# A change to a kernel

A Trainium2 kernel in raw Bass. Each change is traced through the code before it is run; then its result is given, and at the end why.

## The inputs

From the reference program:

~~~python
kernel_name = 'mk_adj_preln_d2_adj_128_8f1b4a'
~~~

The reference program's inputs, by name, type and shape:

~~~text
x: float32 [16, 1024, 128]
adj: float32 [1024, 1024]
L0_gnn_weight: float32 [128, 128]
L0_gnn_bias: float32 [128]
L1_gnn_w3_w: float32 [128, 256]
L1_gnn_w3_b: float32 [128]
L1_gnn_u3_w: float32 [128, 128]
L1_gnn_u3_b: float32 [128]
L1_gnn_w4_w: float32 [128, 256]
L1_gnn_w4_b: float32 [128]
L1_gnn_w5_w: float32 [128, 256]
L1_gnn_w5_b: float32 [128]
L1_gnn_u5_w: float32 [128, 128]
L1_gnn_u5_b: float32 [128]
~~~

## The kernel

This version passes the check below. Parts that the changes do not touch are left out, as marked.

~~~python
import concourse.bass as bass
from concourse import mybir
from contextlib import ExitStack
def gnn_kernel(nc, x, adj, w0, b0, w3, b3, u3, c3, w4, b4, w5, b5, u5, c5, out):
    F32 = mybir.dt.float32
    F16 = mybir.dt.float16
    I32 = mybir.dt.int32
    ACT = mybir.ActivationFunctionType
    ALU = mybir.AluOpType
    BATCHES, NODES, D = x.shape
    P = 128
    BLOCKS = NODES // P
    HALF = NODES // 2
    HB = BLOCKS // 2
    GROUPS = BATCHES // 4
    STEPS = 5
    END = STEPS - 1
# ... lines 18 to 21 left out
    STEP_ORDER = (K_A0, K_S1, K_S2, K_A1, K_S3, K_B1, K_S4)
# ... lines 23 to 27 left out
    PLACE = {K_A0: 0, K_A1: 1, K_B1: 3, K_S2: 4, K_S4: 5, K_S3: 6, K_S1: 7}
    QUARTERS = (0, 3, 2, 1)
    POS = {0: 0, 3: 1, 2: 2, 1: 3}
    SIDES = (slice(0, 4, 3), slice(1, 3))
# ... lines 32 to 37 left out
    NEWTON_STEPS = 3
    MOMENT_OPS = 6 + 4 * NEWTON_STEPS
# ... lines 40 to 45 left out
    with ctx:
# ... lines 47 to 52 left out
        def sem(name):
            return ctx.enter_context(nc.semaphore(name))
# ... lines 55 to 98 left out
        END_PARTS = ((slice(0, 2), slice(2, 4)), (slice(0, 8, 4), slice(2, 8, 5)))
        xr = [sb(f"xr{k}", [P, 2 * BLOCKS, D])[:, :, :] for k in range(3)]
        xr.append(area[:, 3, :, :].rearrange("p q n -> p (q n)").rearrange("p (b d) -> p b d", d=D))
        ysc = sb("ysc", [P, 2 * BLOCKS, D])
# ... lines 103 to 116 left out
        rstd = two("rstd", [P, 2 * BLOCKS])
        var_eps = two("var_eps", [P, 2 * BLOCKS])
        newton = two("newton", [P, 2 * BLOCKS])
        shift = two("shift", [P, 2 * BLOCKS])
# ... lines 121 to 126 left out
        END_BANK = {0: ps_u[0], 3: ps_u[1], 2: ps_u[2], 1: ps_a}
# ... lines 128 to 156 left out
        turned_hi = [sem(f"turned_hi{k}") for k in range(KS)]
        turned_lo = [sem(f"turned_lo{k}") for k in range(KS)]
        end_hi_in = [sem(f"end_hi_in{k}") for k in range(2)]
        end_lo_in = [sem(f"end_lo_in{k}") for k in range(2)]
        first_in = [[sem(f"first_in{s}{k}") for k in range(2)] for s in range(2)]
        prod_done = sem("prod_done")
        r_done = sem("r_done")
        z_done = sem("z_done")
        v_done = sem("v_done")
        l0_done = sem("l0_done")
        end_done = sem("end_done")
        minus_done = sem("minus_done")
        last_hi_in = [sem(f"last_hi_in{q}") for q in range(4)]
        last_lo_in = [sem(f"last_lo_in{q}") for q in range(4)]
        last_part_done = sem("last_part_done")
        kept_done = sem("kept_done")
        moved_done = sem("moved_done")
        last_h_done = sem("last_h_done")
        evac_done = sem("evac_done")
        m_hi_done = sem("m_hi_done")
        h16_hi_done = sem("h16_hi_done")
        s16_hi_done = sem("s16_hi_done")
        r_ready = sem("r_ready")
        z_ready = sem("z_ready")
        rh_hi_done = sem("rh_hi_done")
# ... lines 182 to 187 stand in the diff
        s_done = sem("s_done")
        s16_lo_done = sem("s16_lo_done")
        rh_done = sem("rh_done")
        rh_lo_done = sem("rh_lo_done")
        diff_done = sem("diff_done")
        zdiff_done = sem("zdiff_done")
        h_ready = sem("h_ready")
        x1_ready = sem("x1_ready")
        out_lo_ready = sem("out_lo_ready")
        out_ready = sem("out_ready")
        stats_done = [sem(f"stats_done{layer}") for layer in range(2)]
        n_sum_done = [sem(f"n_sum_done{layer}") for layer in range(2)]
        n_lo_done = [sem(f"n_lo_done{layer}") for layer in range(2)]
        h_first_done = sem("h_first_done")
        x_biased = [sem(f"x_biased{k}") for k in range(2)]
        moment_asked = sem("moment_asked")
        moment_op = [sem(f"moment_op{layer}") for layer in range(2)]
        def quarter(t, q):
            return t[:, HB * q:HB * (q + 1), :]
        def flat(t):
            return t.rearrange("p b d -> p (b d)")
        def rows(t, b0_, k0):
            return t[:, b0_:b0_ + HB, :].rearrange("p b (q k) -> p b q k", k=BLOCKS)[:, :, :, k0:k0 + HB]
        A11, A12 = rows(adj_in, 0, 0), rows(adj_in, 0, HB)
        A21, A22 = rows(adj_in, HB, 0), rows(adj_in, HB, HB)
# ... lines 213 to 243 left out
        def n_layer(p, slot):
            return 2 * p + slot
# ... lines 246 to 265 left out
        def moments(e, p, layer, slot):
            n, op = n_layer(p, slot), moment_op[layer]
            c = MOMENT_OPS * n
            st, v, t, r, g = stats[slot], var_eps[slot], newton[slot], rstd[slot], gap[slot]
# ... lines 270 to 273 left out
            e.tensor_tensor(mean[slot][:, :], st[:, :, 1], st[:, :, 4], op=ALU.add)
            e.tensor_tensor(g[:, :], st[:, :, 1], st[:, :, 4], op=ALU.subtract)
            e.tensor_tensor(v[:, :], st[:, :, 2], st[:, :, 5], op=ALU.add).then_inc(op, 1)
# ... lines 277 to 279 left out
            e.tensor_scalar(v[:, :], v[:, :], 1.0 / D, EPS, ALU.mult, ALU.add).then_inc(op, 1)
# ... lines 281 to 283 left out
            e.tensor_tensor(v[:, :], v[:, :], g[:, :], op=ALU.add).then_inc(op, 1)
            wait_apart(4)
            e.tensor_scalar(r[:, :].bitcast(I32), v[:, :].bitcast(I32), -0.5, RSQRT_GUESS, ALU.mult, ALU.add)
            e.tensor_scalar(g[:, :], v[:, :], 0.5, None, ALU.mult).then_inc(op, 1)
            for k in range(NEWTON_STEPS):
# ... lines 289 to 294 left out
                e.tensor_scalar(t[:, :], t[:, :], -last_by, 1.5 * last_by, ALU.mult, ALU.add).then_inc(op, 1)
                e.wait_ge(op, c + 4 * k + 8)
                e.tensor_tensor(r[:, :], r[:, :], t[:, :], op=ALU.mult).then_inc(op, 1)
            e.wait_ge(op, c + MOMENT_OPS - 1)
            e.tensor_tensor(shift[slot][:, :], mean[slot][:, :], r[:, :], op=ALU.mult).then_inc(op, 1)
        def opening_moments(dve, slot):
            n, op = n_layer(0, slot), moment_op[1]
            c = MOMENT_OPS * n
            st, v, t, r, m = stats[slot], var_eps[slot], newton[slot], rstd[slot], mean[slot]
            dve.wait_ge(stats_done[1], n + 1)
            dve.tensor_tensor(t[:, :], st[:, :, 1], st[:, :, 4], op=ALU.subtract)
            dve.tensor_tensor(v[:, :], st[:, :, 2], st[:, :, 5], op=ALU.add)
            dve.tensor_tensor(m[:, :], st[:, :, 1], st[:, :, 4], op=ALU.add).then_inc(op, 1)
            dve.wait_ge(op, c + 1)
            dve.tensor_scalar(v[:, :], v[:, :], 1.0 / D, EPS, ALU.mult, ALU.add)
# ... lines 310 to 312 left out
            dve.tensor_tensor(v[:, :], v[:, :], t[:, :], op=ALU.add).then_inc(op, 1)
            dve.wait_ge(op, c + 3)
            dve.tensor_scalar(r[:, :].bitcast(I32), v[:, :].bitcast(I32), -0.5, RSQRT_GUESS, ALU.mult, ALU.add
                              ).then_inc(op, 1)
            for k in range(NEWTON_STEPS):
# ... lines 318 to 324 left out
                dve.scalar_tensor_tensor(out=r[:, :], in0=t[:, :], scalar=1.5 * last_by, in1=r[:, :], op0=ALU.add,
                                         op1=ALU.mult).then_inc(op, 1)
            dve.wait_ge(op, c + OPENING_OPS - 1)
            dve.scalar_tensor_tensor(out=shift[slot][:, :], in0=m[:, :], scalar=-0.5, in1=r[:, :], op0=ALU.mult,
                                     op1=ALU.mult).then_inc(op, MOMENT_OPS - OPENING_OPS + 1)
        def n_place_free(e, p, layer, slot, part):
            ks = ((K_A0, K_A1), (K_B1,), (K_S1, K_S2), (K_S3, K_S4))[part]
            if layer == 0 and slot == 1 and p > 0:
                e.wait_ge(prod_done, max(made(g_layer(p, 0), k, LAYER_ORDER) for k in ks))
            elif layer == 0 and p > 1:
                e.wait_ge(prod_done, KS * (g_step(p - 1, 0, 0) + 1))
                e.wait_ge(out_ready, 4 * (p - 1))
            elif layer == 0 and p > 0:
# ... lines 338 to 340 left out
            elif layer == 1 and slot == 0 and p > 0:
                e.wait_ge(prod_done, max(made(g_layer(p, 1), k, LAYER_ORDER) for k in ks))
            elif layer == 1 and slot == 1 and p > 0:
                e.wait_ge(prod_done, max(made(g_step(p - 1, END, 1), k) for k in ks))
            elif layer == 1 and slot == 1:
# ... lines 346 to 348 left out
        def _(sp):
            def batches(p, slot):
                return slice(4 * p + 2 * slot, 4 * p + 2 * slot + 2)
            def load_x(p, slot):
                n = n_layer(p, slot)
# ... lines 354 to 357 left out
                sp.dma_start(xr[n % 4].rearrange("p (n b) d -> p n (b d)", n=2),
                             x_dram[:, batches(p, slot), :]).then_inc(x_loaded[n % 4], 16)
            def store(p, slot):
                n = n_layer(p, slot)
                sp.wait_ge(out_ready, 2 * n + 2)
                sp.dma_start(out_dram[:, batches(p, slot), :],
                             xr[n % 4].rearrange("p (n b) d -> p n (b d)", n=2)
# ... lines 365 to 405 left out
            def turn_first(p, slot):
                n = n_layer(p, slot)
# ... lines 408 to 411 left out
                for q in range(4):
                    for done, source, dest in ((n_hi_done[1], ny_hi if in_ny(p, slot) else nx_hi, h16_hi[slot]),
                                               (n_lo_done[1], ny_lo if in_ny(p, slot) else nx_lo, h16_lo[slot])):
# ... lines 415 to 421 left out
            def layer(p, slot):
                if p == 0 and slot == 1:
                    turn_first(0, 0)
                elif slot == 1:
                    turn_end(p - 1, 0)
            def step(p, t, slot):
# ... lines 428 to 444 left out
                elif t == END:
                    turn(p, t - 1, 1, g)
                elif slot == 1:
                    turn(p, t, 0, g)
                elif t > 0:
                    turn(p, t - 1, 1, g)
            all_rounds(layer, step)
            n = n_layer(GROUPS - 1, 0)
            for k, batch in enumerate((1, 0)):
                sp.wait_ge(out_ready, 2 * n + 1 + k)
                sp.dma_start(out_dram[:, BATCHES - 4 + batch, :], xr[n % 4][:, BLOCKS * batch:BLOCKS * (batch + 1), :
                                                                            ].rearrange("p b d -> p (b d)")
                             ).then_inc(stored[n % 4], 16)
            n = n_layer(GROUPS - 1, 1)
            for q in QUARTERS:
                sp.wait_ge(out_ready, 2 * n + 1 + POS[q])
                sp.dma_start(out_dram[:, BATCHES - 2 + q // 2, (q % 2) * HB * D:(q % 2 + 1) * HB * D],
                             flat(quarter(xr[n % 4], q))).then_inc(stored[n % 4], 16)
# ... lines 463 to 465 left out
        def _(pool):
# ... lines 467 to 471 left out
            def scale_weights():
# ... lines 473 to 475 left out
                nc.gpsimd.tensor_scalar(w_max[:, 0:3], w_max[:, 0:3], m_inv[:, :], 1.0, ALU.mult, ALU.mult
                                        ).then_inc(w_op, 1)
                pool.wait_ge(w_op, 1)
                nc.gpsimd.tensor_scalar(w_max[:, 1:2], w_max[:, 1:2], w_max[:, 0:1], None, ALU.max)
                nc.gpsimd.tensor_scalar(w_max[:, 2:3], w_max[:, 2:3], w_max[:, 4:5], None, ALU.max
                                        ).then_inc(w_op, 1)
                pool.wait_ge(w_op, 2)
                nc.gpsimd.tensor_scalar(w_max[:, 1:2], w_max[:, 1:2], w_max[:, 3:4], None, ALU.max).then_inc(w_op, 1)
                pool.wait_ge(w_op, 3)
                nc.gpsimd.tensor_scalar(w_exp[:, :], w_max[:, 1:3].bitcast(I32), 1.0 / EXP_UNIT, LEAST_EXP,
                                        ALU.mult, ALU.max).then_inc(w_op, 1)
                pool.wait_ge(w_op, 4)
                nc.gpsimd.tensor_scalar(w_scale[:, :].bitcast(I32), w_exp[:, :], -EXP_UNIT,
                                        (254 + TOP_EXP) * EXP_UNIT, ALU.mult, ALU.add)
                nc.gpsimd.tensor_scalar(w_inv[:, :].bitcast(I32), w_exp[:, :], EXP_UNIT, -TOP_EXP * EXP_UNIT,
                                        ALU.mult, ALU.add).then_inc(w_op, 1)
                pool.wait_ge(w_op, 5)
                for w, by, also in ((WZR, GATES, m_inv[:, :]), (WR, GATES, m_inv[:, :]), (WV, CAND, m_inv[:, :]),
                                    (UZR, GATES, 1.0 / SCALE16), (UV, CAND, 1.0 / SCALE16)):
                    last = nc.gpsimd.tensor_scalar(w_raw[:, w, :], w_raw[:, w, :], w_scale[:, by:by + 1], also,
                                                   ALU.mult, ALU.mult)
                last.then_inc(w_scaled, 1)
            def bias_x(p, slot):
                n = n_layer(p, slot)
                pool.wait_ge(b0_in, 16)
# ... lines 501 to 511 stand in the diff
                for slot in range(2):
                    moments(pool, p, 0, slot)
                for slot in range(2):
                    bias_x(p, slot)
                for slot in range(2):
                    moments(pool, p, 1, slot)
        @block.tensor
        def _(pe):
            pe.wait_ge(ident_done, 2)
            def transpose_rows(k, js=range(HB)):
                for j in js:
                    unit = HB * T_RANK[k] + j
                    if k in T_SUMMED:
                        pe.wait_ge(t_sum_done, T_SUMMED[k])
                    else:
                        pe.wait_ge(adj_in_done[j + (HB if k in (K_Y12, K_S4) else 0)], 16)
                    if unit >= len(ps_adj):
                        pe.wait_ge(t_hi_done, unit - len(ps_adj) + 1)
                        pe.wait_ge(t_lo_done, unit - len(ps_adj) + 1)
                    for i in range(HB):
                        last = nc.tensor.transpose(ps_adj[unit % len(ps_adj)][:, i * P:(i + 1) * P],
                                                   T_ROWS[k][:, j, :, i], ident[:, :])
                    last.then_inc(adjT_done, 1)
            def transpose_weights():
                pe.wait_ge(w_scaled, 1)
                pe.wait_ge(t_lo_done, HB * (T_RANK[K_S1] + 1))
                pe.wait_ge(m_lo_done, 3)
                for k in range(1, 6):
                    last = nc.tensor.transpose((ps_v[1], ps_c)[k // 5][:, (k - 1) % 4 * D:((k - 1) % 4 + 1) * D],
                                               w_raw[:, k, :], ident[:, :])
                last.then_inc(wT_done, 1)
            def block_product(k, a_hi, a_lo, js=range(HB)):
                opens, o = k in OPENS, P_BANK[k]
                for j in js:
                    for n, (a, b) in enumerate(((a_hi, t_hi), (a_hi, t_lo), (a_lo, t_hi))):
                        last = nc.tensor.matmul(o[:, :], a[:, PLACE[k], j, :], b[:, k, j, :],
                                                start=(opens and j == 0 and n == 0), stop=(j == HB - 1 and n == 2),
                                                skip_group_check=not opens)
                if js[-1] == HB - 1:
                    last.then_inc(prod_done, 1)
            def bank_free(g, k):
                if g == 2 and k in (K_A0, K_A1):
                    pe.wait_ge(m_lo_done, 4 * g - (1 if k == K_A0 else 0))
                elif k == K_A0 and g > 0:
                    pe.wait_ge(m_lo_done, 4 * (g - 1) + 1 + POS[2])
                elif k == K_S1 and g > 0:
                    pe.wait_ge(c_done, 3 * g)
                elif k == K_S2:
                    pe.wait_ge(evac_done, 3 * g + 1)
                elif k == K_S3:
                    pe.wait_ge(evac_done, 3 * g + 2)
                elif k == K_B1:
                    pe.wait_ge(evac_done, 3 * g + 3)
                elif k == K_S4:
                    pe.wait_ge(c_done, 3 * g + 2)
            def direct_product(g, q):
# ... lines 568 to 570 left out
                elif g == 1:
                    pe.wait_ge(m_lo_done, DIRECT_RANK[q] + 2)
                batch = q // 2
                for half, k in enumerate(DIRECT[DIRECT_RANK[q]][1:]):
# ... lines 575 to 577 left out
                    pe.wait_ge(n_lo_done[0], 4 * g + 2 * batch + 2)
                    for j in range(HB):
                        for n, (a, b) in enumerate(((ny_hi, 0), (ny_hi, 1), (ny_lo, 0))):
                            last = nc.tensor.matmul(o[:, :], a[:, 4 * g + q - q % 2 + half, j, :],
                                                    t_block(b, k)[:, j, :], start=(half == 0 and j == 0 and n == 0),
                                                    stop=(half == 1 and j == HB - 1 and n == 2))
                last.then_inc(prod_done, KS - 3 if DIRECT_RANK[q] == 3 else 1)
            def split_count(n, k):
                return 4 * n + {K_A0: 1, K_A1: 1, K_B1: 2, K_S1: 3, K_S2: 3, K_S3: 4, K_S4: 4}[k]
            def layer_product(p, slot, k, js=range(HB)):
                n = n_layer(p, slot)
                if js[0] == 0:
                    bank_free(g_layer(p, slot), k)
                    pe.wait_ge(n_hi_done[0], split_count(n, k))
                    pe.wait_ge(n_lo_done[0], split_count(n, k))
# ... lines 593 to 601 left out
            def step_product(p, t, slot, k):
# ... lines 603 to 606 left out
                if t == 0:
                    n = n_layer(p, slot)
                    pe.wait_ge(n_hi_done[1], split_count(n, k))
                    pe.wait_ge(n_lo_done[1], split_count(n, k))
# ... lines 611 to 641 left out
            def layer_out(p, slot, q):
                g, n = g_layer(p, slot), n_layer(p, slot)
                pe.wait_ge(m_hi_done, 4 * g + (DIRECT_RANK if p == 0 else POS)[q] + 1)
                pe.wait_ge(m_lo_done, 4 * g + (DIRECT_RANK if p == 0 else POS)[q] + 1)
                for k in range(HB):
# ... lines 647 to 650 left out
                    last = nc.tensor.matmul(out_block, m_lo[:, q, c], w_hi[:, L0, :], start=False, stop=True)
                last.then_inc(l0_done, 1)
            def layer(p, slot):
# ... lines 654 to 670 left out
                elif p == 0:
# ... lines 672 to 694 left out
            def step(p, t, slot):
                g, s, before = g_step(p, t, slot), n_step(p, t, slot), layer_before(p, t, slot)
                step_product(p, t, slot, K_A0)
                if before is None:
                    v_product(s - 1, 2)
                    v_product(s - 1, 1)
                else:
# ... lines 702 to 704 left out
                    for q in QUARTERS[3:] if p == 0 and t == 0 else QUARTERS:
                        layer_out(*before, q)
# ... lines 707 to 720 left out
                if before is not None:
                    pe.wait_ge(x1_ready, 4 * n_layer(*before) + 4)
# ... lines 723 to 753 left out
            def turn_moved(q):
                pe.wait_ge(moved_done, POS[q] + 1)
                for k in range(HB):
                    c = slice(k * P, (k + 1) * P)
                    last = nc.tensor.matmul(END_BANK[q][:, c], cand[:, q, c], ident[:, :], start=False,
                                            stop=True, skip_group_check=True)
                last.then_inc(end_done, 1)
            def turn_state(q):
                pe.wait_ge(last_h_done, POS[q] + 1)
                for k in range(HB):
                    c = slice(k * P, (k + 1) * P)
                    last = nc.tensor.transpose(END_BANK[q][:, c], cand[:, q, c], ident[:, :])
                last.then_inc(end_done, 1)
# ... lines 767 to 773 left out
        def _(act):
# ... lines 775 to 790 left out
                                         ps_adj[unit % len(ps_adj)][:, :].rearrange("p (i q) -> p i q", q=P),
                                         ACT.Identity, scale=top_scale[:, 0:1]).then_inc(t_hi_done, 1)
            def round_weights():
                act.wait_ge(w0_in, 16)
                nc.scalar.activation(w_hi[:, L0, :], w_raw[:, L0, :], ACT.Identity, scale=top_scale[:, 1:2]
                                     ).then_inc(w_hi_done, 1)
            def round_turned_weights():
                act.wait_ge(wT_done, 1)
                nc.scalar.activation(w_hi[:, 1:5, :].rearrange("p k d -> p (k d)"), ps_v[1][:, :], ACT.Copy)
                nc.scalar.activation(w_hi[:, 5, :], ps_c[:, 0:D], ACT.Copy).then_inc(w_hi_done, 1)
            def ysc_free(p, layer, slot):
                if layer == 0 and slot == 0 and p > 0:
                    act.wait_ge(n_lo_done[1], 4 * n_layer(p - 1, 1) + 4)
                elif layer == 0 and slot == 1:
                    act.wait_ge(n_lo_done[0], 4 * n_layer(p, 0) + 4)
                elif layer == 1 and slot == 0:
                    act.wait_ge(n_lo_done[0], 4 * n_layer(p, 1) + 4)
                elif layer == 1 and slot == 1:
                    act.wait_ge(n_lo_done[1], 4 * n_layer(p, 0) + 4)
            def normalise(p, layer, slot, quarters=range(4)):
                n = n_layer(p, slot)
                act.wait_ge(moment_op[layer], MOMENT_OPS * (n + 1))
                if quarters[0] == 0:
                    ysc_free(p, layer, slot)
                source = xr[n % 4]
                for q in quarters:
# ... lines 817 to 823 stand in the diff
                dest8 = dest[:, :, :, :].rearrange("p k b d -> p k (b d)")
                if part < 2:
# ... lines 826 to 831 stand in the diff
                if layer == 0 and p == 0:
                    at = (slice(2 * part, 2 * part + 2), slice(4 * slot + 2 * part, 4 * slot + 2 * part + 2))
                nc.scalar.activation(dest8[:, at[1], :], rows4[:, at[0], :], ACT.Copy
                                     ).then_inc(n_hi_done[layer], 2 if layer == 0 and p == 0 else 1)
            def round_h(s, slot, side):
                act.wait_ge(h_ready, 2 * s + side + 1)
                nc.scalar.activation(h16_hi[slot][:, SIDES[side], :], h[slot][:, SIDES[side], :], ACT.Copy
                                     ).then_inc(h16_hi_done, 1)
            def round_s(p, t, slot, part):
                e = n_sum(p, t, slot)
                act.wait_ge(s_done, 4 * e + 2 * part + 2)
                for k in ((K_S1, K_S2), (K_S3, K_S4))[part]:
                    if e > 0:
                        act.wait_ge(turned_hi[k], 16 * e)
                if p > 0 and t == 0 and slot == 0:
                    act.wait_ge(out_ready, 4 * p - 2)
                nc.scalar.activation(s16_hi[:, 2 * part:2 * part + 2, :], state_sum[:, 2 * part:2 * part + 2, :],
                                     ACT.Copy).then_inc(s16_hi_done, 1)
            def evacuate(g, s, n, order=STEP_ORDER):
                k, q = ((K_A0, 0), (K_S2, 1), (K_S3, 3))[n]
                act.wait_ge(prod_done, made(g, k, order))
                if s > 0:
                    act.wait_ge(h_ready, 2 * (s - 1) + 1 + POS[q] // 2)
                if g > 2:
                    act.wait_ge(m_lo_done, 4 * (g - 1) + POS[q] + 1)
                nc.scalar.activation(m_sum[:, q, :], ps_a[:, :], ACT.Copy).then_inc(evac_done, 1)
            def round_m(g, q, order=STEP_ORDER):
                if g < 2:
                    if g == 1:
                        act.wait_ge(l0_done, POS[q] + 1)
                    act.wait_ge(prod_done, made_direct(g, q))
                    source = direct_bank(g, q)[:, :]
                elif q == 2:
                    act.wait_ge(prod_done, made(g, K_B1, order))
                    source = ps_a[:, :]
                else:
                    act.wait_ge(c_done, 3 * g + {0: 1, 3: 2, 1: 3}[q])
                    source = m_sum[:, q, :]
                nc.scalar.activation(m_hi[:, q, :], source, ACT.Copy, scale=M_SCALE).then_inc(m_hi_done, 1)
# ... lines 871 to 888 left out
            def layer(p, slot):
                g = g_layer(p, slot)
                if p == 0 and slot == 0:
                    normalise(0, 0, 0)
                    act.wait_ge(top_ready, 1)
                    round_rows(K_A0)
                    round_n(0, 0, 0, 0)
                    round_rows(K_A1)
                    round_n(0, 0, 0, 1)
                    round_rows(K_Y12)
                    round_rows(K_S4)
                    round_weights()
                    round_m(g, 0)
                    normalise(0, 0, 1, range(2))
                    round_m(g, 2)
                    round_n(0, 0, 1, 0)
                    round_rows(K_S1)
                    normalise(0, 0, 1, range(2, 4))
                    round_m(g, 3)
                    round_n(0, 0, 1, 1)
                    round_m(g, 1)
                    round_rows(K_S2)
                    round_turned_weights()
                    act.wait_ge(bias_done, 1)
                elif p == 0:
                    round_m(g, 0)
                    round_m(g, 2)
                    round_rows(K_S3)
# ... lines 917 to 923 stand in the diff
                    round_n(0, 1, 0, 2)
                else:
                    t, other = (END, 0) if slot == 1 else (END - 1, 1)
                    s = n_step(p - 1, t, other)
                    candidate(s, 3)
                    if slot == 1:
                        round_n(p, 0, 1, 3)
                    candidate(s, 2)
                    candidate(s, 1)
                    evacuate(g, s + 1, 0, LAYER_ORDER)
                    round_h(s, other, 0)
                    evacuate(g, s + 1, 1, LAYER_ORDER)
                    round_h(s, other, 1)
                    if slot == 0:
                        normalise(p, 0, 1, range(1))
                    evacuate(g, s + 1, 2, LAYER_ORDER)
                    round_m(g, 0, LAYER_ORDER)
                    round_m(g, 3, LAYER_ORDER)
                    if slot == 0:
                        normalise(p, 0, 1, range(1, 2))
                    round_m(g, 2, LAYER_ORDER)
                    if slot == 1:
                        normalise(p, 1, 0, range(2))
                    if slot == 0:
                        round_s(p - 1, t, other, 0)
                    round_m(g, 1, LAYER_ORDER)
                    if slot == 0:
                        round_s(p - 1, t, other, 1)
            def step(p, t, slot):
                g, s, before = g_step(p, t, slot), n_step(p, t, slot), layer_before(p, t, slot)
                first0, first1 = t == 0 and slot == 0, t == 0 and slot == 1
                if before is None:
# ... lines 956 to 959 left out
                    if steps_ahead(p, t, slot, 2, 1):
                        normalise(p + 1, 0, 0, range(1))
                    if steps_ahead(p, t, slot, 3, 0):
                        normalise(p + 1, 0, 0, range(2, 3))
                    if first0:
                        normalise(p, 1, 1, range(2))
                    if first1:
                        round_n(p, 1, 1, 3)
# ... lines 968 to 971 left out
                    if steps_ahead(p, t, slot, 2, 1):
                        normalise(p + 1, 0, 0, range(1, 2))
                    if steps_ahead(p, t, slot, 3, 0):
                        normalise(p + 1, 0, 0, range(3, 4))
                    if first0:
                        normalise(p, 1, 1, range(2, 3))
                    round_h(s - 1, 1 - slot, 1)
                    evacuate(g, s, 1)
                    if sums:
                        round_s(before_p, before_t, 1 - slot, 0)
                        round_s(before_p, before_t, 1 - slot, 1)
                    if first0:
                        round_n(p, 1, 1, 0)
                        normalise(p, 1, 1, range(3, 4))
                        round_n(p, 1, 1, 1)
                else:
                    if t == 0:
                        round_n(p, 1, 0, 3)
                    if t == END and slot == 0:
                        normalise(p + 1, 0, 1, range(2, 4))
                    if t == END and slot == 1:
                        round_n(p + 1, 1, 0, 0)
                        normalise(p + 1, 1, 0, range(2, 4))
                    evacuate(g, s, 0, order_of(p, t, slot))
                    if t == END and slot == 0:
                        round_n(p + 1, 0, 1, 0)
# ... lines 998 to 1022 stand in the diff
                sigmoid_z(s, 0)
                sigmoid_r(s, 2)
                if steps_ahead(p, t, slot, END, 1):
                    round_n(p + 1, 1, 0, 2)
                sigmoid_z(s, 3)
                sigmoid_r(s, 1)
                round_rh(s, 2)
                candidate(s, 0)
                round_rh(s, 1)
                if steps_ahead(p, t, slot, 3, 1):
                    round_n(p + 1, 0, 0, 2)
                if steps_ahead(p, t, slot, END, 0):
                    round_n(p + 1, 0, 1, 2)
                if first0:
                    round_n(p, 1, 1, 2)
                if steps_ahead(p, t, slot, END, 1):
                    round_n(p + 1, 1, 0, 3)
                sigmoid_z(s, 2)
                sigmoid_z(s, 1)
                if steps_ahead(p, t, slot, 3, 1):
                    round_n(p + 1, 0, 0, 3)
            act.sem_inc(evac_done, 6)
            all_rounds(layer, step)
            s = n_step(GROUPS - 1, END, 1)
            for q in (3, 2, 1):
                candidate(s, q)
        @block.vector
        def _(dve):
            def block_top(b):
                dve.wait_ge(adj_in_done[b], 16)
                last = nc.vector.tensor_reduce(block_max[:, b:b + 1], adj_in[:, b, :], axis=mybir.AxisListType.X,
                                               op=ALU.max, apply_absolute_value=True)
                if b == BLOCKS - 1:
                    last.then_inc(top_op, 1)
            def top_factors():
# ... lines 1058 to 1075 left out
                nc.vector.tensor_scalar(top_inv[:, :].bitcast(I32), top_exp[:, :], EXP_UNIT, -TOP_EXP * EXP_UNIT,
                                        ALU.mult, ALU.add).then_inc(top_op, 1)
                nc.vector.tensor_scalar(top_scale[:, :].bitcast(I32), top_exp[:, :], -EXP_UNIT,
                                        (254 + TOP_EXP) * EXP_UNIT, ALU.mult, ALU.add)
# ... lines 1080 to 1083 left out
            def sum_rows(k):
# ... lines 1085 to 1087 left out
                elif k == K_S2:
                    dve.wait_ge(t_sum_done, 1)
                    nc.vector.tensor_sub(t2_rows, A22, A11).then_inc(t_sum_done, 1)
                elif k == K_S3:
# ... lines 1092 to 1130 left out
            def statistics0(p, slot):
                n = n_layer(p, slot)
                source = xr[n % 4]
                dve.wait_ge(x_loaded[n % 4], 16 * (n // 4 + 1))
                for b in range(2 * BLOCKS):
                    last = nc.vector.bn_stats(stats[slot][:, b, :], source[:, b, :])
                last.then_inc(stats_done[0], 1)
            def layer_sum(p, slot):
                n = n_layer(p, slot)
                x1 = xr[n % 4]
                dve.wait_ge(x_biased[slot], 16 * (p + 1))
                def quarter_stats(q):
                    dve.wait_ge(x1_ready, 4 * n + POS[q] + 1)
                    for b in range(HB * q, HB * (q + 1)):
                        last = nc.vector.bn_stats(stats[slot][:, b, :], x1[:, b, :])
                    if POS[q] == 3:
                        last.then_inc(stats_done[1], 1)
                for k, q in enumerate(QUARTERS):
                    dve.wait_ge(l0_done, 4 * n + POS[q] + 1)
                    nc.vector.scalar_tensor_tensor(out=flat(quarter(x1, q)), in0=L_BANK[q][:, :], scalar=l0_inv[:, :],
                                                   in1=flat(quarter(x1, q)), op0=ALU.mult, op1=ALU.add
# ... lines 1152 to 1155 left out
            def rest_n(p, layer, slot, part):
                n, hi, lo = n_layer(p, slot), *((nx_hi, nx_lo) if layer == 1 and not in_ny(p, slot) else (ny_hi, ny_lo))
                rows4 = ysc[:, :, :].rearrange("p (q b) d -> p q (b d)", q=4)
                hi8 = hi[:, :, :, :].rearrange("p k b d -> p k (b d)")
                lo8 = lo[:, :, :, :].rearrange("p k b d -> p k (b d)")
                dve.wait_ge(n_hi_done[layer], 4 * n + (2 * part + 2 if layer == 0 and p == 0 else part + 1))
                n_place_free(dve, p, layer, slot, part)
                at = ((slice(0, 2), slice(0, 2)), (slice(3, 4), slice(3, 4)) if layer == 0 else
                      (slice(2, 4), slice(2, 4)), (slice(0, 4, 3), slice(4, 8, 3)), (slice(1, 3), slice(5, 7)))[part]
                if layer == 0 and p == 0:
                    at = (slice(2 * part, 2 * part + 2), slice(4 * slot + 2 * part, 4 * slot + 2 * part + 2))
                nc.vector.tensor_sub(lo8[:, at[1], :], rows4[:, at[0], :], hi8[:, at[1], :]
                                     ).then_inc(n_lo_done[layer], 2 if layer == 0 and p == 0 else 1)
            def sum_n(p, layer, slot, parts=range(2)):
                n, done = n_layer(p, slot), n_sum_done[layer]
                a0, a1, b0_, b1 = (flat(quarter(ysc, q)) for q in range(4))
                if 0 in parts:
                    dve.wait_ge(n_lo_done[layer], 4 * n + 2)
                    if layer == 0:
                        dve.wait_ge(y_ready[0], 4 * n + 4)
# ... lines 1176 to 1182 left out
            def first_h(p, slot, parts=range(2)):
                for k in parts:
                    part = (slice(None), slice(2 * k, 2 * k + 2), slice(None))
                    dve.wait_ge(first_in[slot][k], 4 * 16 * (p + 1))
                    nc.vector.tensor_add(h[slot][part], h16_hi[slot][part], h16_lo[slot][part]
                                         ).then_inc(h_first_done, 1)
# ... lines 1189 to 1193 left out
            def rest_m(g, q):
                dve.wait_ge(m_hi_done, 4 * g + (DIRECT_RANK if g < 2 else POS)[q] + 1)
                source = ps_a[:, :] if q == 2 else m_sum[:, q, :]
                if g < 2:
                    source = direct_bank(g, q)[:, :]
                nc.vector.scalar_tensor_tensor(out=m_lo[:, q, :], in0=source, scalar=M_SCALE, in1=m_hi[:, q, :],
                                               op0=ALU.mult, op1=ALU.subtract).then_inc(m_lo_done, 1)
            def new_state(s, slot, side):
                part = (slice(None), SIDES[side], slice(None))
                dve.wait_ge(cand_ready, 4 * s + 2 * side + 2)
                nc.vector.scalar_tensor_tensor(out=cand[part], in0=cand[part], scalar=SCALE16, in1=h[slot][part],
# ... lines 1205 to 1207 left out
                nc.vector.tensor_mul(cand[part], cand[part], z[part]).then_inc(zdiff_done, 1)
                dve.wait_ge(zdiff_done, 2 * s + side + 1)
                nc.vector.tensor_add(h[slot][part], h[slot][part], cand[part]).then_inc(h_ready, 1)
            def rest_h16(s, slot, side):
                part = (slice(None), SIDES[side], slice(None))
                dve.wait_ge(h16_hi_done, 2 * s + side + 1)
                nc.vector.tensor_sub(h16_lo[slot][part], h[slot][part], h16_hi[slot][part]).then_inc(h16_lo_done, 1)
            def sum_state(e, s, slot, k):
# ... lines 1216 to 1220 left out
                elif k == 1:
                    dve.wait_ge(s_done, 4 * e + 1)
                    nc.vector.tensor_sub(s2, s1, a0).then_inc(s_done, 1)
                elif k == 2:
# ... lines 1225 to 1228 left out
            def rest_s(e, part):
                two_of = (slice(None), slice(2 * part, 2 * part + 2), slice(None))
                dve.wait_ge(s16_hi_done, 2 * e + part + 1)
                for k in ((K_S1, K_S2), (K_S3, K_S4))[part]:
# ... lines 1233 to 1241 left out
            def output(p, slot, high, batch):
                n = n_layer(p, slot)
                x1 = xr[n % 4][:, BLOCKS * batch:BLOCKS * (batch + 1), :].rearrange("p (q b) d -> p q (b d)", q=2)
                part = (n16_hi if high else n16_lo)[slot][:, END_PARTS[slot][batch], :, :].rearrange("p q b d -> p q (b d)")
# ... lines 1246 to 1248 left out
                nc.vector.scalar_tensor_tensor(out=x1, in0=part, scalar=1.0 / SCALE16, in1=x1, op0=ALU.mult,
                                               op1=ALU.add).then_inc(out_ready if high else out_lo_ready, 1)
            def last_output(q, high, second):
                n = n_layer(GROUPS - 1, 0)
                x1 = quarter(xr[n % 4], q)
# ... lines 1254 to 1256 left out
                op = nc.vector.scalar_tensor_tensor(
                    out=x1, in0=(n16_hi if high else n16_lo)[0][:, END_PLACE[0][q], :, :], scalar=1.0 / SCALE16,
                    in1=x1, op0=ALU.mult, op1=ALU.add)
                if not second:
                    op.then_inc(last_part_done, 1)
                elif q in (1, 2):
# ... lines 1263 to 1275 left out
            def layer(p, slot):
                g = g_layer(p, slot)
                if p == 0 and slot == 0:
# ... lines 1279 to 1283 left out
                    rest_n(0, 0, 0, 0)
                    rest_rows(K_A1)
                    rest_n(0, 0, 0, 1)
# ... lines 1287 to 1293 left out
                    rest_m(g, 0)
                    sum_rows(K_S2)
                    rest_m(g, 2)
                    sum_rows(K_S3)
                    rest_rows(K_S1)
                    rest_n(0, 0, 1, 0)
                    rest_m(g, 3)
                    rest_n(0, 0, 1, 1)
                    rest_m(g, 1)
# ... lines 1303 to 1305 left out
                elif p == 0:
                    rest_m(g, 0)
                    layer_sum(0, 0)
                    opening_moments(dve, 0)
                    rest_m(g, 2)
                    rest_rows(K_S3)
                    rest_n(0, 1, 0, 0)
                    rest_m(g, 3)
                    rest_rows(K_B1)
                    rest_n(0, 1, 0, 1)
                    rest_m(g, 1)
                    sum_n(0, 1, 0)
                    rest_n(0, 1, 0, 2)
                else:
                    t, other = (END, 0) if slot == 1 else (END - 1, 1)
                    s, e = n_step(p - 1, t, other), n_sum(p - 1, t, other)
                    if slot == 1:
                        rest_n(p, 0, 1, 2)
                    new_state(s, other, 0)
                    new_state(s, other, 1)
                    if slot == 1:
                        rest_n(p, 0, 1, 3)
# ... lines 1328 to 1331 left out
                    rest_m(g, 0)
                    rest_m(g, 3)
                    if slot == 0:
                        sum_state(e, s, other, 0)
                    rest_m(g, 2)
# ... lines 1337 to 1342 left out
                    rest_m(g, 1)
                    if slot == 0:
                        rest_s(e, 0)
            def step(p, t, slot):
                g, s, before = g_step(p, t, slot), n_step(p, t, slot), layer_before(p, t, slot)
                other, first0, first1 = 1 - slot, t == 0 and slot == 0, t == 0 and slot == 1
                if before is None:
# ... lines 1350 to 1355 left out
                    if first1:
                        rest_n(p, 1, 1, 3)
                    if sums:
                        sum_state(e, s - 1, other, 0)
                    rest_h16(s - 1, other, 0)
                    if sums:
                        for k in range(1, 4):
                            sum_state(e, s - 1, other, k)
                    rest_h16(s - 1, other, 1)
                else:
                    sums = False
                    if t == 0:
                        rest_n(p, 1, 0, 3)
                    if t == END and slot == 0:
                        rest_s(n_sum(p, END - 1, 1), 1)
                    if t == END and slot == 1:
                        rest_n(p + 1, 1, 0, 0)
                        for high in (False, True):
                            for batch in range(2):
                                output(p, 0, high, batch)
                        rest_n(p + 1, 1, 0, 1)
                    layer_sum(*before)
                    if t == 0:
                        opening_moments(dve, 1)
                    if t == END and slot == 0:
                        rest_n(p + 1, 0, 1, 0)
# ... lines 1382 to 1389 stand in the diff
                last = t == END and slot == 1 and final(p)
                if last:
                    last_output(0, True, False)
                    last_output(0, False, True)
                    last_output(3, True, False)
                    last_output(3, False, True)
                if steps_ahead(p, t, slot, END, 1):
# ... lines 1397 to 1404 stand in the diff
                    last_output(2, True, False)
# ... lines 1406 to 1426 stand in the diff
                rest_m(g, 1)
                if first0:
                    sum_n(p, 1, 1, [0])
                if last:
                    last_output(1, True, False)
                if steps_ahead(p, t, slot, END, 0):
                    sum_n(p + 1, 0, 1, [1])
                if steps_ahead(p, t, slot, 3, 0):
                    rest_n(p + 1, 0, 0, 0)
                if steps_ahead(p, t, slot, 3, 1):
                    sum_n(p + 1, 0, 0, [1])
                times_h(s, slot, 2)
                if last:
                    last_output(1, False, True)
                    keep(s, 0)
                if first0:
                    sum_n(p, 1, 1, [1])
                if steps_ahead(p, t, slot, END, 1):
                    rest_n(p + 1, 1, 0, 2)
                times_h(s, slot, 1)
                rest_rh(s, 2)
                if last:
                    keep(s, 3)
                rest_rh(s, 1)
                if last:
                    keep(s, 2)
                if first0:
                    rest_n(p, 1, 1, 2)
                    first_h(p, 1)
                if steps_ahead(p, t, slot, END, 1):
                    rest_n(p + 1, 1, 0, 3)
# ... lines 1458 to 1461 left out
                if steps_ahead(p, t, slot, 3, 0):
                    rest_n(p + 1, 0, 0, 1)
                    sum_n(p + 1, 0, 0, [0])
                if steps_ahead(p, t, slot, 3, 1):
                    rest_n(p + 1, 0, 0, 2)
                    rest_n(p + 1, 0, 0, 3)
# ... lines 1468 to 1473 left out
            s, n = n_step(GROUPS - 1, END, 1), n_layer(GROUPS - 1, 1)
# ... lines 1475 to 1481 left out
            for q in QUARTERS:
                dve.wait_ge(end_done, POS[q] + 1)
                x1 = flat(quarter(xr[n % 4], q))
                nc.vector.scalar_tensor_tensor(out=x1, in0=END_BANK[q][:, :], scalar=1.0 / SCALE16, in1=x1,
                                               op0=ALU.mult, op1=ALU.add).then_inc(out_ready, 1)
# ... lines 1487 to 1504 left out
~~~

## The check

Each version is built for the chip and then run in the instruction-level simulator with its race detector on. The run must end, and the outputs must be finite and agree with the reference within bounds. A version can fail by a data race, a semaphore race, a deadlock, NaN or inf, wrong values, a read of memory that it has not written, or a refusal by the build. The simulator fills memory that was never written with NaN and refuses most reads of bytes that still belong to an earlier tile.

## Change 1, to the kernel above

~~~diff
--- before.py
+++ after.py
@@ -182,6 +182,8 @@
         cand_ready = sem("cand_ready")
         y_ready = [sem(f"y_ready{layer}") for layer in range(2)]
         n_hi_done = [sem(f"n_hi_done{layer}") for layer in range(2)]
+        y_late_done = sem("y_late_done")
+        y_late_op = sem("y_late_op")
         c_done = sem("c_done")
         m_lo_done = sem("m_lo_done")
         h16_lo_done = sem("h16_lo_done")
@@ -501,11 +503,24 @@
                 pool.wait_ge(y_ready[0], 4 * n + 4)
                 pool.dma_start(xr[n % 4], b0_rows[:, :].unsqueeze(1).to_broadcast([P, 2 * BLOCKS, D]),
                                accum_op=ALU.add).then_inc(x_biased[slot], 16)
+            def normalise_late(slot):
+                n = n_layer(0, slot)
+                pool.wait_ge(moment_op[1], MOMENT_OPS * (n + 1))
+                pool.wait_ge(n_lo_done[1 - slot], 4)
+                for b in range(2 * HB, 4 * HB):
+                    last = nc.gpsimd.tensor_scalar(ysc[:, b, :], xr[n][:, b, :], rstd[slot][:, b:b + 1],
+                                                   shift[slot][:, b:b + 1], ALU.mult, ALU.add)
+                last.then_inc(y_late_op, 1)
+                pool.wait_ge(y_late_op, slot + 1)
+                nc.gpsimd.tensor_scalar(ysc[:, 2 * HB:4 * HB, :], ysc[:, 2 * HB:4 * HB, :], 0.0, None, ALU.max
+                                        ).then_inc(y_late_done, 1)
             moments(pool, 0, 0, 0)
             bias_x(0, 0)
             moments(pool, 0, 0, 1)
             scale_weights()
             bias_x(0, 1)
+            for slot in range(2):
+                normalise_late(slot)
             pool.wait_ge(top_spread, 1)
             nc.gpsimd.tensor_scalar(minus_ident, ident[:, :], -1.0, None, ALU.mult).then_inc(minus_done, 1)
             for p in range(1, GROUPS):
@@ -817,7 +832,7 @@
                     for b in range(HB * q, HB * (q + 1)):
                         last = nc.scalar.activation(ysc[:, b, :], source[:, b, :], ACT.Relu,
                                                     bias=shift[slot][:, b:b + 1], scale=rstd[slot][:, b:b + 1])
-                    last.then_inc(y_ready[layer], 1)
+                    last.then_inc(y_ready[layer], 3 if p == 0 and layer == 1 and q == 1 else 1)
             def round_n(p, layer, slot, part):
                 n, dest = n_layer(p, slot), nx_hi if layer == 1 and not in_ny(p, slot) else ny_hi
                 rows4 = ysc[:, :, :].rearrange("p (q b) d -> p q (b d)", q=4)
@@ -826,6 +841,8 @@
                     act.wait_ge(y_ready[layer], 4 * n + 2 * part + 2)
                 else:
                     act.wait_ge(n_sum_done[layer], 4 * n + part + 1)
+                if p == 0 and layer == 1 and part == 1:
+                    act.wait_ge(y_late_done, slot + 1)
                 n_place_free(act, p, layer, slot, part)
                 at = ((slice(0, 2), slice(0, 2)), (slice(3, 4), slice(3, 4)) if layer == 0 else
                       (slice(2, 4), slice(2, 4)), (slice(0, 4, 3), slice(4, 8, 3)), (slice(1, 3), slice(5, 7)))[part]
@@ -917,7 +934,6 @@
                     normalise(0, 1, 0, range(2))
                     round_n(0, 1, 0, 0)
                     round_m(g, 3)
-                    normalise(0, 1, 0, range(2, 4))
                     round_rows(K_B1)
                     round_n(0, 1, 0, 1)
                     round_m(g, 1)
@@ -998,25 +1014,26 @@
                         round_n(p + 1, 0, 1, 1)
                     if t == END and slot == 1:
                         round_n(p + 1, 1, 0, 1)
-                    if t == 0:
-                        normalise(0, 1, 1, range(2))
                     evacuate(g, s, 1, order_of(p, t, slot))
                     if t == 0:
-                        normalise(0, 1, 1, range(2, 3))
+                        round_m(g, 0)
                 evacuate(g, s, 2, order_of(p, t, slot))
-                if before is not None and t == 0:
-                    normalise(0, 1, 1, range(3, 4))
-                    round_n(0, 1, 1, 0)
-                round_m(g, 0)
+                if p > 0 or not first0:
+                    round_m(g, 0)
                 round_m(g, 3)
                 if first0 and p == 0:
-                    round_n(p, 1, 1, 1)
+                    normalise(0, 1, 1, range(2))
                 if steps_ahead(p, t, slot, 3, 0):
                     round_n(p + 1, 0, 0, 0)
                     round_n(p + 1, 0, 0, 1)
-                round_m(g, 2)
+                if p > 0 or not first0:
+                    round_m(g, 2)
                 sigmoid_r(s, 0)
                 sigmoid_r(s, 3)
+                if first0 and p == 0:
+                    round_n(0, 1, 1, 0)
+                    round_m(g, 2)
+                    round_n(0, 1, 1, 1)
                 round_rh(s, 0)
                 round_rh(s, 3)
                 round_m(g, 1)
@@ -1382,8 +1399,6 @@
                         rest_n(p + 1, 0, 1, 1)
                 if first0 and p > 0:
                     rest_n(p, 1, 1, 0)
-                elif first0:
-                    first_h(0, 0)
                 sum_m(g, 0, order_of(p, t, slot))
                 if first0 and p > 0:
                     first_h(p, 0, range(1))
@@ -1397,8 +1412,11 @@
                     sum_n(p + 1, 1, 0, [0])
                 if sums:
                     rest_s(e, 0)
-                rest_m(g, 0)
+                if p > 0 or not first0:
+                    rest_m(g, 0)
                 sum_m(g, 3, order_of(p, t, slot))
+                if first0 and p == 0:
+                    rest_m(g, 0)
                 if first0 and p > 0:
                     first_h(p, 0, range(1, 2))
                 if last:
@@ -1406,21 +1424,26 @@
                 if sums:
                     rest_s(e, 1)
                 rest_m(g, 3)
+                if first0 and p == 0:
+                    first_h(0, 0)
                 if last:
                     last_output(2, False, True)
                 if steps_ahead(p, t, slot, END, 0):
                     sum_n(p + 1, 0, 1, [0])
                 if steps_ahead(p, t, slot, END, 1):
                     sum_n(p + 1, 1, 0, [1])
-                if first0 and p == 0:
-                    rest_n(0, 1, 1, 0)
-                if first0:
+                if first0 and p > 0:
                     rest_n(p, 1, 1, 1)
-                rest_m(g, 2)
+                if p > 0 or not first0:
+                    rest_m(g, 2)
                 if t == 0:
                     dve.wait_ge(h_first_done, 2 * n_layer(p, slot) + 2)
                 times_h(s, slot, 0)
                 times_h(s, slot, 3)
+                if first0 and p == 0:
+                    rest_n(0, 1, 1, 0)
+                    rest_m(g, 2)
+                    rest_n(0, 1, 1, 1)
                 rest_rh(s, 0)
                 sum_m(g, 1, order_of(p, t, slot))
                 rest_rh(s, 3)
~~~

### Trace

1. The hunks, in order.
   - Two new semaphores: `y_late_done`, `y_late_op`.
   - Pool gains `normalise_late(slot)`, called for slots 0 and 1 after `bias_x(0, 1)` and before `minus_ident`. It reads `xr[n]`, `rstd`, `shift` and writes `ysc[:, 2*HB:4*HB, :]`.
   - ACT `normalise`: the increment of `y_ready[layer]` becomes 3 for p = 0, layer 1, q = 1.
   - ACT `round_n`: for p = 0, layer 1, part 1 it also waits on `y_late_done`.
   - ACT `layer(0, 1)`: `normalise(0, 1, 0, range(2, 4))` is removed.
   - ACT `step`: the opening step's `normalise(0, 1, 1, ...)`, `round_n` and `round_m` calls move.
   - DVE `step`: `first_h(0, 0)`, `rest_m(g, 0)`, `rest_m(g, 2)`, `rest_n(0, 1, 1, 0)` and `rest_n(0, 1, 1, 1)` move, in several hunks.

2. Operands of the new Pool instructions. `tensor_scalar` takes one tensor input with two `[P, 1]` pointer scalars, `rstd[slot]` and `shift[slot]`, both made by `two(...)` and used the same way by ACT as scale and bias. Every operand is in SBUF: `ysc` comes from `sb(...)`, and `xr` from `sb(...)` or a view of `area`. The Trainium skill's rule that GPSIMD cannot access PSUM is therefore not touched. The second instruction reads what the first ones wrote, behind `pool.wait_ge(y_late_op, slot + 1)`, with the increment on the last writer. Each block's columns stay on the same partitions, so the same Q7 cores own them. No objection here.

3. Counts of `y_ready[1]`. For slot 0, n = 0: q = 0 adds 1, and q = 1 adds 3, so the total is 4. `round_n(0, 1, 0, 0)` waits for `4 * n + 2 * part + 2` = 2, and part 1 waits for 4. Both are met after q = 1. For slot 1, n = 1: the count goes 5, then 8, against waits of 6 and 8. Those numbers stand, and quarters 2 and 3 are covered by `y_late_done` instead: slot 0 needs 1, slot 1 needs 2, and Pool adds one per slot.

4. When may Pool overwrite `ysc`? The ACT version of this write was gated by `ysc_free`. For layer 1, slot 0 that is `n_lo_done[0]` at `4 * n_layer(0, 1) + 4` = 8. For layer 1, slot 1 it is `n_lo_done[1]` at `4 * n_layer(0, 0) + 4` = 4. The list is indexed by layer: `n_lo_done = [sem(f"n_lo_done{layer}") for layer in range(2)]`. The new function writes `pool.wait_ge(n_lo_done[1 - slot], 4)`.
   - Slot 0: index 1, so `n_lo_done[1] >= 4`.
   - Slot 1: index 0, so `n_lo_done[0] >= 4`.

   Compared with `ysc_free`, slot 0 waits on layer 1's own counter, where layer 0's counter at 8 was meant to open the buffer. Question: can `n_lo_done[1]` reach 4 before Pool has done slot 0?

5. Producers of `n_lo_done[1]`. The printed increment is in `rest_n`: `.then_inc(n_lo_done[layer], 2 if layer == 0 and p == 0 else 1)`, so layer 1 adds 1 per part. The first four are slot 0's parts 0 to 3. Each waits `n_hi_done[layer]` at `4 * n + part + 1`, so 1, 2, 3, 4 for n = 0.

6. Producers of `n_hi_done[1]`. `round_n` adds 1 per part for layer 1. ACT in `layer(0, 1)` runs `normalise(0, 1, 0, range(2))`, `round_n(0, 1, 0, 0)`, `round_m(g, 3)`, `round_rows(K_B1)`, `round_n(0, 1, 0, 1)`. Part 0 needs only `y_ready[1] >= 2`, so `n_hi_done[1]` reaches 1. Part 1 now also has `act.wait_ge(y_late_done, slot + 1)`, which is `y_late_done >= 1`.

7. Producer of `y_late_done`. The only printed increment is the last instruction of `normalise_late`, after the wait of step 4. The chain on real values:
   - Pool, slot 0: waits `n_lo_done[1] >= 4`. Its value is at most 1, from `rest_n(0, 1, 0, 0)`.
   - DVE: `rest_n(0, 1, 0, 1)` waits `n_hi_done[1] >= 2`. Its value is 1.
   - ACT: `round_n(0, 1, 0, 1)` waits `y_late_done >= 1`. Its value is 0.

   Pool waits on DVE, DVE on ACT, ACT on Pool. Could a later call lift the count? All later layer-1 `rest_n` calls stand behind this one in DVE's program, and all later layer-1 `round_n` calls behind ACT's blocked one. The skill says ScalarE and VectorE queues are strict FIFO, so nothing passes a blocked wait. Could `n_lo_done[1]` start above zero, as `act.sem_inc(evac_done, 6)` does for another counter? The passing `ysc_free` uses 4 for slot 0's completion, and `split_count` is `4 * n` plus at most 4, which fits a counter starting at zero. The cycle stays closed.

8. Does something fail before that cycle? Until ACT reaches `round_n(0, 1, 0, 1)`, the only reordered work in play is `normalise(0, 1, 0, range(2))`, unmoved and still behind `ysc_free`, and the y_ready count checked in step 3. Pool has written none of `ysc`. `minus_ident` is now behind the blocked wait on Pool, and later users would also stall, but that is a consequence.

9. The remaining moves, briefly. In ACT's `step`, `round_n(0, 1, 1, 0)` follows `sigmoid_r(s, 3)` and precedes `round_m(g, 2)`; DVE mirrors it with `rest_n(0, 1, 1, 0)`, `rest_m(g, 2)`, `rest_n(0, 1, 1, 1)` after `times_h(s, slot, 3)`. These lie in `step(0, 0, 0)`, after `layer(0, 1)`, so they are never reached. Slot 1's weaker `n_lo_done[0] >= 4` alone would not protect slot 0's quarters of `ysc`, but Pool runs slot 1 only after slot 0, whose wait covers the reads.

10. Weighing. The cycle of steps 4 to 7 does not depend on timing: each of three in-order engines holds a wait that only the next one can satisfy. It is the first fault met, before any output and before any Pool write to `ysc`. The forecast is a deadlock in the opening group's layer for slot 1, found when the simulator stops.

Verdict before the run: it deadlocks (chance of passing: 3 in 100).

### Result

The version deadlocked.

~~~text
DeadlockException: Deadlock detected!
simulate(): machine quiescent with 23 timeline(s) still parked — deadlock:
  core 0 I-11704: parked on SemWait { wait: SyncWait { sync_type: semaphore, id: 190, ant_name: Some("y_late_done"), wait_mode: sem_ge_imm, wait_value: Some(1), wait_reg: None }, receive_overhead_ns: 8 }
  core 0 I-15066: parked on SemWait { wait: SyncWait { sync_type: semaphore, id: 189, ant_name: Some("n_hi_done1"), wait_mode: sem_ge_imm, wait_value: Some(2), wait_reg: None }, receive_overhead_ns: 7 }
  core 0 I-1668: parked on SemWait { wait: SyncWait { sync_type: semaphore, id: 210, ant_name: Some("n_lo_done1"), wait_mode: sem_ge_imm, wait_value: Some(4), wait_reg: None }, receive_overhead_ns: 35 }
[cut]
~~~

## Trying a fix

Steps 4 to 7 found it: the parked waits on `y_late_done` (1), `n_hi_done1` (2) and `n_lo_done1` (4) are their ACT, DVE and Pool links; the list is cut. `normalise_late` must index `n_lo_done` by `slot`, with the thresholds of `ysc_free`: 8 and 4.

~~~diff
--- before.py
+++ after.py
@@ -507,5 +507,5 @@
                 n = n_layer(0, slot)
                 pool.wait_ge(moment_op[1], MOMENT_OPS * (n + 1))
-                pool.wait_ge(n_lo_done[1 - slot], 4)
+                pool.wait_ge(n_lo_done[slot], 4 * n_layer(0, 1 - slot) + 4)
                 for b in range(2 * HB, 4 * HB):
                     last = nc.gpsimd.tensor_scalar(ysc[:, b, :], xr[n][:, b, :], rstd[slot][:, b:b + 1],
~~~

Slot 0 now waits for `n_lo_done[0]` at 8, reached by `rest_n(0, 0, 1, 1)` without `y_late_done`; slot 1 waits for `n_lo_done[1]` at 4, after slot 0's last read of `ysc`. Both match `ysc_free`. The risk is in what the deadlock hid: the reordered opening step, left-out waits, and `minus_done`, now behind slot 1. The printed counts keep their order, so a pass is likely. Chance of passing: 86 in 100.

The patched version passed the check.

The run confirms that the patched `pool.wait_ge` removes the deadlock and that the hidden opening step passes; the patched version was not run on a chip. The patch cures the fault with the order that `ysc_free` gave and gives up no part of the change. The forecast's risk over left-out waits and `minus_done` did not show. The moved opening-step hunks were tested together, so none is proven alone.

## Why change 1 failed

Where a wait guards a buffer write, the increments that it awaits have to be ordered after the buffer's previous uses, and must not depend on that write. For `ysc` in the opening group the previous users are layer 0's slot 1 and then layer 1's slot 0. Before the change ACT wrote these quarters itself, behind `ysc_free` and ahead of the `round_n` part that reads them.

A chip would stop too: the waits come from the code, and the Trainium skill's page on debugging hangs lists an unsatisfiable set of semaphore waits as a cause of hangs (not run).

The trace in hindsight. The forecast of a deadlock was right. Steps 4 to 7 decided it and hold: the index `1 - slot` read against `ysc_free`, then the ring.

Step 7's counter starting at zero is an inference from `ysc_free` and `split_count`; the message, which parks Pool's wait, settles that the count stayed below the target. Step 9 says of slot 0 that its "wait covers the reads". It could do so only by holding Pool's write until after the reads that need that write, so it is no protection; the patched version gives slot 1 its own wait for them. Step 1 says that the opening step's `normalise(0, 1, 1, ...)` calls move; only the one for `range(2)` moves, and the calls for quarters 2 and 3 are removed, as `normalise_late` takes their place.

To carry over. When a buffer write moves to another engine, compare its new wait, index and value, with the guard it replaces, and follow the awaited counter's producers back to see whether any of them waits for the moved write.
